# A change to a kernel

A Trainium2 kernel in raw Bass. Each change is traced through the code before it is run; then its result is given, and at the end why.

## The inputs

The reference program's inputs, by name, type and shape:

~~~text
L0_attn_out: float32 [16, 512, 128]
L0_attn_W_write: float32 [128, 128]
L0_attn_W_read: float32 [128, 128]
L0_attn_decay: float32 [2]
L0_attn_log_alpha: float32 [2]
L0_ffn_router_w: float32 [8, 128]
L0_ffn_w1: float32 [8, 256, 128]
L0_ffn_b1: float32 [8, 256]
L0_ffn_w2: float32 [8, 128, 256]
L0_ffn_b2: float32 [8, 128]
L0_c: float32 [16, 128]
L0_wmod: float32 [128, 768]
~~~

## The kernel

This version passes the check below. Parts that the changes do not touch are left out, as marked.

~~~python
from contextlib import ExitStack
import concourse.bass as bass
from concourse import mybir
F32 = mybir.dt.float32
F32R = mybir.dt.float32r
U32 = mybir.dt.uint32
ALU = mybir.AluOpType
ACT = mybir.ActivationFunctionType
P = 128
EPS = 1e-5
GATE_FLOOR = 0.25
E_CONST = 2.718281828459045
SA, CA, GA, SB, CB, GB = range(6)
HALVES = 2
class Batch:
    def __init__(self, pair, k=0):
        self.n = pair * 2 + k
        self.par = k % 2
        self.half = pair + k // 2
    def next(self):
        later = Batch(0, 0)
        later.n, later.par, later.half = self.n + 1, 1 - self.par, self.half + self.par
        return later
def wait(engine, semaphore, value):
    if isinstance(value, int) and value <= 0:
        return
    engine.wait_ge(semaphore, value)
def stand_alone(engine, passed):
    engine.sem_inc(passed, 1)
def adaln_retention_moe(nc, x, w_write, w_read, decay, log_alpha, router_w, w1, b1, w2, b2, c, wmod, out):
    B, T, D = x.shape
    H = decay.shape[0]
    DH = D // H
    E, F = b1.shape
    NC = T // P
    NM = 6
    EH = E * HALVES
    assert D == P and F == HALVES * P and T == 512 and H == 2 and EH == 16 and B % 2 == 0
    LAST = (B - 4) // 2
    PIECES = 4
    EP = E // PIECES
    combine_dram = nc.dram_tensor("combine_rows", [2, NC, E, P], F32, kind="Internal").ap()
    with ExitStack() as ctx:
        def sb(name, shape, dt=F32):
            return ctx.enter_context(nc.sbuf_tensor(name, shape, dt))
        def psum(name, shape):
            return ctx.enter_context(nc.psum_tensor(name, shape, F32))
        def sem(name):
            return ctx.enter_context(nc.semaphore(name))
        ident = sb("ident", [P, P])
# ... lines 51 to 55 left out
        lag = sb("lag", [P, NC * P])
        steps = sb("steps", [P, 3 * P])
        back = sb("back", [P, 3 * DH])
        expert_ids = sb("expert_ids", [P, NC, E])
        same_head = sb("same_head", [P, 3, P])
        mask = sb("mask", [P, H, NC * P])
        wk_decay = sb("wk_decay", [P, 3, P])
        rk_decay = sb("rk_decay", [P, 3 * P])
        decay_all = sb("decay_all", [P, H])
        decay_row = sb("decay_row", [P, 1])
        alpha_row = sb("alpha_row", [P, 1])
        dtmp = sb("dtmp", [P, 4, 3])
        gelu_warm = sb("gelu_warm", [P, 3])
        loggam = sb("loggam", [P, 3])
        chunk_decay = sb("chunk_decay", [P, 1])
        c_sb = sb("c_sb", [B, P])
        silu_c = sb("silu_c", [B, 4, P])
        silu_ct = sb("silu_ct", [P, B])
        wmod_sb = sb("wmod_sb", [P, NM * P])
# ... lines 75 to 81 left out
        wwt = sb("wwt", [P, P])
        wrt = sb("wrt", [P, P])
        rwt = sb("rwt", [P, E])
        b1t = sb("b1t", [P, EH])
        b2t = sb("b2t", [P, E])
# ... lines 87 to 135 left out
        bank1 = psum("bank1", [P, T])
        bank2 = psum("bank2", [P, T])
        bank3 = psum("bank3", [P, T])
        N_SMALL = 6
        N_DECAY = 1 + 2 * H
        s_small = sem("small_loaded")
        s_c = sem("c_loaded")
        s_decay = sem("decay_loaded")
        w1_loaded = sem("w1_loaded")
        w2_loaded = sem("w2_loaded")
        x_loaded = [sem(f"x_loaded{i}") for i in range(2)]
        s_pool = sem("pool_const")
        s_act = sem("act_const")
        s_dve = sem("dve_const")
        s_dve0 = sem("dve_setup_steps")
        s_turn = sem("small_weights_turned")
        s_mask = sem("masks_ready")
        x_rows = x.rearrange("b (c p) d -> b p c d", p=P)
        out_rows = out.rearrange("b (c p) d -> b p c d", p=P)
        def chunks(ap):
            return ap.rearrange("p (c d) -> p c d", d=P)
# ... lines 157 to 176 left out
        h_ready = sem("h_ready")
# ... lines 178 to 212 left out
        y_added = sem("y_added")
        ROUTER_STEPS = 7
        START = 12
        PREPARE = ({11: (0, 1), 12: (2, 3), 14: (4, 5)}, {0: (6, 7)})
        def first(a):
            return isinstance(a.n, int) and a.n == 0
        def blocks_of(q):
            hi, lo = (w1_hi, w1_lo) if q < 4 else (w2_hi, w2_lo)
            es = slice(4 * (q % 4), 4 * (q % 4) + 4)
            return (ps_mid + ps_y)[q % 4], hi[:, es, :], lo[:, es, :]
        def run_slots(engine, slot):
            slot(None, None, Batch(0, 0), None, PREPARE[0])
            slot(None, Batch(0, 0), Batch(0, 1), None, PREPARE[1])
            slot(Batch(0, 0), Batch(0, 1), Batch(0, 2), None)
            for k in (1, 2):
                slot(Batch(0, k), Batch(0, k + 1), Batch(0, k + 2), Batch(0, k - 1))
            with engine.Fori(1, LAST, 1) as pair:
                for k in (1, 2):
                    slot(Batch(pair, k), Batch(pair, k + 1), Batch(pair, k + 2), Batch(pair, k - 1))
            slot(Batch(LAST, 1), Batch(LAST, 2), Batch(LAST, 3), Batch(LAST, 0))
            slot(Batch(LAST, 2), Batch(LAST, 3), None, Batch(LAST, 1))
            slot(Batch(LAST, 3), None, None, Batch(LAST, 2))
            slot(None, None, None, Batch(LAST, 3))
        with nc.Block() as block:
            @block.sync
            def _(sp):
                sp.dma_start(chunks(x_in[:, 0, :]), x_rows[0]).then_inc(x_loaded[0], 16)
                sp.dma_start(c_sb[:], c).then_inc(s_c, 16)
                sp.dma_start(wmod_sb[:], wmod).then_inc(s_small, 16)
                for dst, src in ((ww_sb, w_write), (wr_sb, w_read), (rw_sb, router_w), (b2_sb, b2)):
                    sp.dma_start(dst[:], src).then_inc(s_small, 16)
                sp.dma_start(b1_sb[:], b1.rearrange("e (a f) -> (e a) f", a=HALVES)).then_inc(s_small, 16)
                sp.dma_start(chunks(x_in[:, 1, :]), x_rows[1]).then_inc(x_loaded[1], 16)
                for q in range(4):
                    es = slice(4 * q, 4 * q + 4)
                    sp.dma_start(w1_raw[:, es, :],
                                 w1.rearrange("e (a f) h -> f (e a) h", a=HALVES)[:, es, :]).then_inc(w1_loaded, 16)
                for q in range(4):
                    es = slice(2 * q, 2 * q + 2)
                    sp.dma_start(w2_raw[:, es, :], w2.rearrange("e h f -> h e f")[:, es, :]).then_inc(w2_loaded, 16)
                def hold(semaphore, value):
                    wait(sp, semaphore, value)
                    stand_alone(sp, sp_passed)
                def load_x(a):
                    hold(x1_ready, a.n - 1)
                    sp.dma_start(chunks(x_in[:, a.par, :]), x_rows[a.n]).then_inc(x_loaded[a.par], 16)
                def store(f):
                    hold(out_ready, f.n + 1)
                    sp.dma_start(out_rows[f.n], chunks(out_sb[:, f.par, :])).then_inc(out_stored[f.par], 16)
                def spread_combine(a):
                    hold(combine_copied, a.n + 1)
                    for j in range(PIECES):
                        hold(combine_loaded[a.par][j], 16 * a.half)
                    sp.dma_start(combine_dram[a.par].rearrange("c e t -> (c e) t"),
                                 combine_t[:]).then_inc(combine_stored, 16)
                    hold(combine_stored, 16 * (a.n + 1))
                    hold(y_weighted, E * (a.n - 1))
                    for j in range(PIECES):
                        es = slice(j * EP, (j + 1) * EP)
                        sp.dma_start(combine_all[:, a.par, :, es, :],
                                     combine_dram[a.par, :, es, :].partition_broadcast(P)).then_inc(
                                         combine_loaded[a.par][j], 16)
                def slot(b, late, early, f, prepare={}):
                    if f is not None:
                        store(f)
                    if isinstance(late, Batch) and early is not None and not (isinstance(early.n, int) and early.n == B - 1):
                        load_x(early.next())
                    if late is not None:
                        spread_combine(late)
                run_slots(sp, slot)
                for i in range(2):
                    sp.wait_ge(out_stored[i], 16 * (B // 2))
            @block.tensor
            def _(pe):
                mm, turn = nc.tensor.matmul, nc.tensor.transpose
                def w1_block(m, k):
                    if k == 0:
                        if isinstance(m.n, int) and m.n == 0:
                            pe.wait_ge(weights_lo, 8)
                        pe.wait_ge(h2_hi_ready, m.n + 1)
                        pe.wait_ge(h2_lo_ready, m.n + 1)
                    wait(pe, g_hi_ready, EH * m.n + k - 1)
                    dst = ps_mid[k % 2][:]
                    mm(dst, w1_hi[:, k, :], h2_hi[:, m.par, :], start=True, stop=False)
                    mm(dst, w1_hi[:, k, :], h2_lo[:, m.par, :], start=False, stop=False)
                    mm(dst, w1_lo[:, k, :], h2_hi[:, m.par, :], start=False, stop=True).then_inc(mid_ready, 1)
# ... lines 299 to 307 left out
                def turn_four(dst, src, done):
                    for i in range(NC):
                        last = turn(dst[:, i * P:(i + 1) * P], src[:, i * P:(i + 1) * P], ident[:])
                    last.then_inc(done, 1)
                def turn_xhat(a):
                    pe.wait_ge(normalized[0], a.n + 1)
                    wait(pe, z_ready, a.n)
                    turn_four(bank0, xhat[:, 0, :], xhat_turned)
                def turn_ffn(f, late):
                    pe.wait_ge(f_scaled, f.n + 1)
                    if late is not None:
                        pe.wait_ge(values_copied, late.n + 1)
                    else:
                        pe.wait_ge(logits_copied, B)
                    turn_four(bank1, f_t, ffn_turned)
                def scores(a):
                    pe.wait_ge(h_ready, a.n + 1)
                    wait(pe, h2_hi_ready, a.n)
                    wait(pe, reads_copied, a.n)
                    for i in range(NC):
                        for h in range(H):
                            rows = slice(h * DH, (h + 1) * DH)
                            last = mm([bank2, bank3][h][:, i * P:(i + 1) * P], h_t[rows, i * P:(i + 1) * P],
                                      h_t[rows, i * P + 1:(i + 1) * P + 1], start=True, stop=True)
                    last.then_inc(scores_ready, 1)
                    for i in range(NC - 1):
                        last = turn(bank0[:, i * P:(i + 1) * P], h_t[:, i * P:(i + 1) * P], ident[:])
                    last.then_inc(wk_turned, 1)
                def values(a):
                    wait(pe, logits_copied, a.n)
                    for i in range(NC):
                        last = mm(bank1[:, i * P:(i + 1) * P], h_t[:, i * P + 1:(i + 1) * P + 1], wwt[:],
                                  start=True, stop=True)
                    last.then_inc(values_ready, 1)
                def updates(a):
                    pe.wait_ge(wk_scaled, a.n + 1)
                    pe.wait_ge(values_copied, a.n + 1)
                    pe.wait_ge(scores_masked, a.n + 1)
                    for i in range(NC - 1):
                        last = mm(bank2[:, i * P:(i + 1) * P], wk_g[:, i * P:(i + 1) * P], v_sb[:, i * P:(i + 1) * P],
                                  start=True, stop=True)
                    last.then_inc(updates_ready, 1)
# ... lines 350 to 361 left out
                def mix(a):
                    pe.wait_ge(reads_copied, a.n + 1)
                    mm(bank0[:], wrt[:], r_t[:], start=True, stop=True).then_inc(mixed_ready, 1)
                def turn_z(a):
                    pe.wait_ge(z_ready, a.n + 1)
                    wait(pe, out_ready, a.n - 1)
                    turn_four(bank1, z_t, z_turned)
                def turn_xhat2(a):
                    pe.wait_ge(normalized[1], a.n + 1)
                    turn_four(bank2, xhat[:, 1, :], xhat2_turned)
                def router(a):
                    pe.wait_ge(h2_ready, a.n + 1)
                    for i in range(NC):
                        last = mm(bank1[:, i * E:(i + 1) * E], h2[:, i * P:(i + 1) * P], rwt[:], start=True, stop=True)
                    last.then_inc(logits_ready, 1)
                def turn_combine(a, early):
                    pe.wait_ge(combine_ready, a.n + 1)
                    if early is not None:
                        pe.wait_ge(scores_masked, early.n + 1)
                    turn(bank3[0:NC * E, 0:P], combine[:].rearrange("p c e -> p (c e)"),
                         ident[:]).then_inc(combine_turned, 1)
                def turn_weights(q):
                    bank, _, _ = blocks_of(q)
                    pe.wait_ge(w1_loaded if q < 4 else w2_loaded, 64)
                    wait(pe, weights_lo, q - 3)
                    for j in range(4):
                        eh = 4 * (q % 4) + j
                        src = w1_raw[:, eh, :] if q < 4 else w2_raw[:, eh // 2, (eh % 2) * P:(eh % 2 + 1) * P]
                        last = turn(bank[:, j * P:(j + 1) * P], src, ident[:])
                    last.then_inc(weights_turned, 1)
                early_parts = {10: turn_xhat, 12: scores, 13: values}
                late_parts = {1: reads, 2: mix, 4: turn_z, 9: turn_xhat2, 11: router}
                def slot(b, late, early, f, prepare={}):
                    for k in range(EH):
                        for q in prepare.get(k, ()):
                            turn_weights(q)
                        if b is not None and k + 2 < EH:
                            w1_block(b, k + 2)
                        elif late is not None and b is not None and k + 2 >= EH:
                            w1_block(late, k + 2 - EH)
                        elif late is not None and b is None and k == START:
                            w1_block(late, 0)
                            w1_block(late, 1)
                        if late is not None and k in late_parts:
                            late_parts[k](late)
                        if early is not None and k in early_parts:
                            early_parts[k](early)
                        if late is not None and k == 14:
                            turn_combine(late, early)
                        if f is not None and k == 3:
                            turn_ffn(f, late)
                        if b is not None:
                            w2_block(b, k)
                        if early is not None and k == 15:
                            updates(early)
                pe.wait_ge(s_pool, 2)
                pe.wait_ge(s_small, 16 * N_SMALL)
                nc.tensor.transpose(bank2[:, 0:P], ww_sb[:], ident[:])
                nc.tensor.transpose(bank2[:, P:2 * P], wr_sb[:], ident[:])
                nc.tensor.transpose(bank2[:, 256:256 + E], rw_sb[:], ident[0:E, 0:E])
                nc.tensor.transpose(bank2[:, 272:272 + EH], b1_sb[:], ident[0:EH, 0:EH])
                nc.tensor.transpose(bank2[:, 288:288 + E], b2_sb[:], ident[0:E, 0:E]).then_inc(s_turn, 1)
                pe.wait_ge(s_dve, 3)
                nc.tensor.transpose(bank3[:, NM * B:(NM + 1) * B], silu_c[:, 3, :], ident[0:B, 0:B]).then_inc(s_turn, 1)
                pe.wait_ge(s_dve, 4)
                for j in range(NM):
                    last = nc.tensor.matmul(bank3[:, j * B:(j + 1) * B], wmod_sb[:, j * P:(j + 1) * P], silu_ct[:],
                                            start=True, stop=True)
                last.then_inc(s_turn, 1)
                run_slots(pe, slot)
            @block.scalar
            def _(act):
                def hidden(m, k):
                    s = EH * m.n + k
                    act.wait_ge(mid_ready, s + 1)
                    wait(act, g_lo_ready, s - 3)
                    nc.scalar.activation(g[:, k % 4, :], ps_mid[k % 2][:], ACT.Gelu,
                                         bias=b1t[:, k:k + 1]).then_inc(g_ready, 1)
                    wait(act, y_parts, s - 3)
                    nc.scalar.activation(g_hi[:, k % 4, :], ps_mid[k % 2][:], ACT.Gelu,
                                         bias=b1t[:, k:k + 1]).then_inc(g_hi_ready, 1)
                def modulated_h(a):
                    act.wait_ge(xhat_turned, a.n + 1)
                    act.wait_ge(cur_ready, a.n + 1)
                    wait(act, values_ready, a.n)
                    wait(act, rk_scaled, a.n)
                    wait(act, ga_h_ready, a.n)
                    nc.scalar.activation(h_t[:, 1:1 + T], bank0[:], ACT.Identity, bias=cur[:, a.par, SA:SA + 1],
                                         scale=cur[:, a.par, CA:CA + 1]).then_inc(h_ready, 1)
                def copy_values(a):
                    act.wait_ge(values_ready, a.n + 1)
                    wait(act, reads_ready, a.n)
                    nc.scalar.activation(v_sb[:], bank1[:], ACT.Copy).then_inc(values_copied, 1)
                def copy_reads(a):
                    act.wait_ge(reads_ready, a.n + 1)
                    wait(act, mixed_ready, a.n)
                    nc.scalar.activation(r_t[:], bank3[:], ACT.Copy).then_inc(reads_copied, 1)
                def modulated_h2(a):
# ... lines 460 to 467 left out
                def copy_combine(a):
                    act.wait_ge(combine_turned, a.n + 1)
                    wait(act, combine_stored, 16 * a.n)
                    nc.scalar.activation(combine_t[:], bank3[0:NC * E, 0:P], ACT.Copy).then_inc(combine_copied, 1)
                def weights_high(q):
                    bank, hi, _ = blocks_of(q)
                    act.wait_ge(weights_turned, q + 1)
                    nc.scalar.activation(hi, chunks(bank[:]), ACT.Copy).then_inc(weights_hi, 1)
                early_parts = {10: modulated_h, 13: copy_values}
                late_parts = {1: copy_reads, 9: modulated_h2, 14: copy_combine}
                def slot(b, late, early, f, prepare={}):
                    for k in range(EH):
                        for q in prepare.get(k, ()):
                            weights_high(q)
                        if b is not None and k + 2 < EH:
                            hidden(b, k + 2)
                        elif late is not None and b is not None and k + 2 >= EH:
                            hidden(late, k + 2 - EH)
                        elif late is not None and b is None and k == START:
                            hidden(late, 0)
                            hidden(late, 1)
                        if late is not None and k in late_parts:
                            late_parts[k](late)
                        if early is not None and k in early_parts:
                            early_parts[k](early)
                act.dma_start(decay_all[:], decay.partition_broadcast(P)).then_inc(s_decay, 16)
                for h in range(H):
                    rows = slice(h * DH, (h + 1) * DH)
                    act.dma_start(decay_row[rows, :], decay[h:h + 1].partition_broadcast(DH)).then_inc(s_decay, 16)
                    act.dma_start(alpha_row[rows, :], log_alpha[h:h + 1].partition_broadcast(DH)).then_inc(s_decay, 16)
                act.wait_ge(s_decay, 16 * N_DECAY)
                nc.scalar.activation(dtmp[:, 0, 0:H], decay_all[:], ACT.Exp, scale=-1.0)
                nc.scalar.activation(dtmp[:, 0, H:H + 1], decay_row[:], ACT.Exp, scale=-1.0)
                nc.scalar.activation(alpha_row[:], alpha_row[:], ACT.Exp).then_inc(s_act, 1)
                act.wait_ge(s_c, 16)
                nc.scalar.activation(silu_c[:, 0, :], c_sb[:], ACT.Exp, scale=-1.0).then_inc(s_act, 1)
                act.wait_ge(s_dve, 1)
                nc.scalar.activation(loggam[:], dtmp[:, 2, :], ACT.Ln).then_inc(s_act, 1)
                act.wait_ge(s_act, 3)
                act.wait_ge(s_dve, 2)
                for h in range(H):
                    nc.scalar.activation(mask[:, h, :], lag[:], ACT.Exp, scale=loggam[:, h:h + 1]).then_inc(s_act, 1)
                act.wait_ge(s_pool, 4)
                for h in range(H):
                    nc.scalar.activation(wk_decay[:, :, h * DH:(h + 1) * DH],
                                         back[:].rearrange("p (a b) -> p a b", a=3), ACT.Exp,
                                         scale=loggam[:, h:h + 1])
                nc.scalar.activation(rk_decay[:], steps[:], ACT.Exp, scale=loggam[:, H:H + 1])
                nc.scalar.activation(chunk_decay[:], loggam[:, H:H + 1], ACT.Exp, scale=float(P)).then_inc(s_act, 1)
                nc.scalar.activation(gelu_warm[:], loggam[:], ACT.Gelu)
                run_slots(act, slot)
            @block.vector
            def _(dve):
                tt, ts, stt = nc.vector.tensor_tensor, nc.vector.tensor_scalar, nc.vector.scalar_tensor_tensor
                def split(m, k):
                    s = EH * m.n + k
                    dve.wait_ge(g_hi_ready, s + 1)
                    wait(dve, y_parts, s - 3)
                    tt(g_lo[:, k % 4, :], g[:, k % 4, :], g_hi[:, k % 4, :].bitcast(F32),
                       ALU.subtract).then_inc(g_lo_ready, 1)
# ... lines 528 to 534 left out
                def statistics(a, which, src):
                    for i in range(NC):
                        last = nc.vector.bn_stats(stats[:, which, i, :], src[:, i * P:(i + 1) * P])
                    last.then_inc(ln_stats[which], 1)
# ... lines 539 to 545 left out
                def start(a):
                    dve.wait_ge(x_loaded[a.par], 16 * (a.half + 1))
                    statistics(a, 0, x_in[:, a.par, :])
                    aggregate(a, 0)
                def pick_modulation(a):
                    if first(a):
                        modulation()
                    wait(dve, z_ready, a.n - 1)
                    nc.vector.tensor_copy(cur[:, a.par, :], mods[:, a.n, :]).then_inc(cur_ready, 1)
                def mask_scores(a):
                    dve.wait_ge(scores_ready, a.n + 1)
                    if first(a):
                        dve.wait_ge(s_mask, H)
                        dve.wait_ge(s_act, 6)
                    wait(dve, reads_ready, a.n)
                    tt(kept[:, 0, :], bank2[:], mask[:, 0, :], ALU.mult)
                    tt(kept[:, 1, :], bank3[:], mask[:, 1, :], ALU.mult).then_inc(scores_masked, 1)
                def scale_wk(a):
                    dve.wait_ge(wk_turned, a.n + 1)
                    wait(dve, updates_ready, a.n)
                    tt(chunks(wk_g[:]), chunks(bank0[:, 0:3 * P]), wk_decay[:], ALU.mult).then_inc(wk_scaled, 1)
# ... lines 567 to 575 left out
                def gate_mixed(a):
                    dve.wait_ge(mixed_ready, a.n + 1)
                    dve.wait_ge(ga_h_ready, a.n + 1)
                    wait(dve, z_turned, a.n)
                    stt(out=z_t[:], in0=bank0[:], scalar=cur[:, a.par, GA:GA + 1], in1=ga_h[:], op0=ALU.mult,
                        op1=ALU.add).then_inc(z_ready, 1)
                def residual(a):
                    dve.wait_ge(z_turned, a.n + 1)
                    tt(x1[:, a.par, :], x_in[:, a.par, :], bank1[:], ALU.add).then_inc(x1_ready, 1)
                    dve.wait_ge(x1_ready, a.n + 1)
                    statistics(a, 1, x1[:, a.par, :])
                def aggregate_x1(a):
                    aggregate(a, 1)
# ... lines 589 to 628 left out
                def scale_ffn(f):
                    dve.wait_ge(y_added, (E - 1) * (f.n + 1))
                    ts(f_t[:], y_sum[:], mods[:, f.n, GB:GB + 1], None, ALU.mult).then_inc(f_scaled, 1)
                def finish(f):
                    dve.wait_ge(ffn_turned, f.n + 1)
                    wait(dve, out_stored[f.par], 16 * f.half)
                    tt(out_sb[:, f.par, :], x1[:, f.par, :], bank1[:], ALU.add).then_inc(out_ready, 1)
                def modulation():
                    dve.wait_ge(s_turn, 2)
                    nc.vector.tensor_copy(silu_ct[:], bank3[:, NM * B:(NM + 1) * B]).then_inc(s_dve, 1)
                    nc.vector.tensor_copy(wwt[:], bank2[:, 0:P])
                    nc.vector.tensor_scalar(wrt[:], bank2[:, P:2 * P], alpha_row[:], None, ALU.mult)
                    nc.vector.tensor_copy(rwt[:], bank2[:, 256:256 + E])
                    nc.vector.tensor_copy(b1t[:], bank2[:, 272:272 + EH])
                    nc.vector.tensor_copy(b2t[:], bank2[:, 288:288 + E])
                    dve.wait_ge(s_turn, 3)
                    nc.vector.tensor_copy(mods[:].rearrange("p b j -> p j b"),
                                          bank3[:, 0:NM * B].rearrange("p (j b) -> p j b", j=NM)).then_inc(s_dve0, 1)
                    dve.wait_ge(s_dve0, 5)
                    for j in (CA, CB):
                        nc.vector.tensor_scalar(mods[:, :, j], mods[:, :, j], 1.0, None, ALU.add)
                    gates = ((0, GA), (1, GB))
                    for i, j in gates:
                        nc.vector.tensor_scalar(gate_tmp[:, i, 0, :], mods[:, :, j], -1.0, None, ALU.mult)
                        last = nc.vector.tensor_scalar(gate_tmp[:, i, 1, :], mods[:, :, j], 0.0, 2.0, ALU.is_ge, ALU.mult)
                    last.then_inc(s_dve0, 1)
                    dve.wait_ge(s_dve0, 6)
                    for i, j in gates:
                        last = nc.vector.tensor_tensor(gate_tmp[:, i, 2, :], gate_tmp[:, i, 0, :], mods[:, :, j], ALU.max)
                    last.then_inc(s_dve0, 1)
                    dve.wait_ge(s_dve0, 7)
                    for i, j in gates:
                        last = nc.vector.tensor_scalar(gate_tmp[:, i, 3, :], gate_tmp[:, i, 2, :], GATE_FLOOR, None, ALU.max)
                    last.then_inc(s_dve0, 1)
                    dve.wait_ge(s_dve0, 8)
                    for i, j in gates:
                        last = nc.vector.scalar_tensor_tensor(out=mods[:, :, j], in0=gate_tmp[:, i, 1, :], scalar=-1.0,
                                                              in1=gate_tmp[:, i, 3, :], op0=ALU.add, op1=ALU.mult)
                    last.then_inc(s_dve0, 1)
                    dve.wait_ge(s_dve0, 9)
                def weights_low(q):
                    bank, hi, lo = blocks_of(q)
                    dve.wait_ge(weights_hi, q + 1)
                    tt(lo, chunks(bank[:]), hi.bitcast(F32), ALU.subtract).then_inc(weights_lo, 1)
                early_parts = {1: start, 9: pick_modulation, 13: mask_scores, 14: scale_wk, 15: states}
                late_parts = {2: gate_mixed, 4: residual, 5: aggregate_x1, 11: route, 12: route_indices, 13: route_end}
                def slot(b, late, early, f, prepare={}):
                    for k in range(EH):
                        for q in prepare.get(k, ()):
                            weights_low(q)
                        if b is not None and k + 1 < EH:
                            split(b, k + 1)
                        elif late is not None and k + 1 == EH:
                            split(late, 0)
                        if f is not None and k == 0:
                            weigh(f, E - 1)
                        if b is not None and k % 2 == 0 and k:
                            weigh(b, k // 2 - 1)
                        if f is not None and k == 2:
                            scale_ffn(f)
                        if late is not None and k in late_parts:
                            late_parts[k](late)
                        if early is not None and k in early_parts:
                            early_parts[k](early)
                        if f is not None and k == 3:
                            finish(f)
                nc.vector.memset(h_t[:, 0:1], 0.0)
                nc.vector.memset(same_head[:], 0.0).then_inc(s_dve0, 1)
                dve.wait_ge(s_dve0, 1)
                for h in range(H):
                    nc.vector.memset(same_head[h * DH:(h + 1) * DH, :, h * DH:(h + 1) * DH], 1.0)
                dve.wait_ge(s_act, 1)
                nc.vector.tensor_scalar(dtmp[:, 1, :], dtmp[:, 0, :], 1.0, None, ALU.add).then_inc(s_dve0, 1)
                dve.wait_ge(s_dve0, 2)
                nc.vector.reciprocal(dtmp[:, 2, :], dtmp[:, 1, :]).then_inc(s_dve, 1)
                dve.wait_ge(s_pool, 3)
                nc.vector.tensor_scalar(lag[:], lag[:], 0.0, None, ALU.max).then_inc(s_dve, 1)
                dve.wait_ge(s_act, 2)
                nc.vector.tensor_scalar(silu_c[:, 1, :], silu_c[:, 0, :], 1.0, None, ALU.add).then_inc(s_dve0, 1)
                dve.wait_ge(s_dve0, 3)
                nc.vector.reciprocal(silu_c[:, 2, :], silu_c[:, 1, :]).then_inc(s_dve0, 1)
                dve.wait_ge(s_dve0, 4)
                nc.vector.tensor_tensor(silu_c[:, 3, :], silu_c[:, 2, :], c_sb[:], ALU.mult).then_inc(s_dve, 1)
                run_slots(dve, slot)
            @block.gpsimd
            def _(pool):
                def normalize(a, which, src, turned):
                    pool.wait_ge(ln_moments[which], a.n + 1)
                    nc.gpsimd.tensor_tensor(var_eps[:, which, :], moments[:, which, :, 1], eps_tile[:],
                                            ALU.add).then_inc(eps_added[which], 1)
# ... lines 719 to 730 left out
                def split_h2(a):
                    pool.wait_ge(h2_hi_ready, a.n + 1)
                    wait(pool, mid_ready, EH * (a.n - 1))
                    nc.gpsimd.tensor_tensor(h2_lo[:, a.par, :], h2[:], h2_hi[:, a.par, :].bitcast(F32),
                                            ALU.subtract).then_inc(h2_lo_ready, 1)
                def scale_h(a):
                    pool.wait_ge(h_ready, a.n + 1)
                    if first(a):
                        pool.wait_ge(s_act, 6)
                    wait(pool, reads_ready, a.n)
                    wait(pool, z_ready, a.n)
                    nc.gpsimd.tensor_tensor(rk_g[:], h_t[:, 1 + P:1 + T], rk_decay[:], ALU.mult).then_inc(rk_scaled, 1)
                    nc.gpsimd.tensor_scalar(ga_h[:], h_t[:, 1:1 + T], cur[:, a.par, GA:GA + 1], 0.0, ALU.mult,
                                            ALU.add).then_inc(ga_h_ready, 1)
                def exp_gap(a):
                    pool.wait_ge(gap_ready, a.n + 1)
                    wait(pool, combine_ready, a.n)
                    nc.gpsimd.tensor_tensor(gap_exp[:], e_base[:], gap[:], ALU.pow).then_inc(gap_exp_ready, 1)
# ... lines 749 to 757 left out
                def slot(b, late, early, f, prepare={}):
                    for k in range(EH):
                        if f is not None and k == 0:
                            add_y(f, E - 1)
                        if b is not None and k % 2 == 0 and k >= 4:
                            add_y(b, k // 2 - 1)
                        if early is not None and k == 1:
                            normalize(early, 0, x_in[:, early.par, :], xhat_turned)
                        if late is not None and k == 5:
                            normalize(late, 1, x1[:, late.par, :], xhat2_turned)
                        if late is not None and k == 9:
                            split_h2(late)
                        if late is not None and k == 11:
                            exp_gap(late)
                        if early is not None and k == 11:
                            scale_h(early)
# ... lines 774 to 786 left out
                               allow_small_or_imprecise_dtypes=True)
                nc.gpsimd.iota(expert_ids[:], pattern=[[0, NC], [1, E]], base=0, channel_multiplier=0,
                               allow_small_or_imprecise_dtypes=True).then_inc(s_pool, 1)
                for h in range(H):
                    pool.wait_ge(s_act, 4 + h)
                    nc.gpsimd.affine_select(out=mask[:, h, :], in_=mask[:, h, :], compare_op=ALU.is_gt, fill=0.0,
                                            base=0, pattern=[[0, NC], [1, P]], channel_multiplier=-1).then_inc(s_mask, 1)
                run_slots(pool, slot)
_INS = ["L0_attn_out", "L0_attn_W_write", "L0_attn_W_read", "L0_attn_decay", "L0_attn_log_alpha",
        "L0_ffn_router_w", "L0_ffn_w1", "L0_ffn_b1", "L0_ffn_w2", "L0_ffn_b2", "L0_c", "L0_wmod"]
def kernel(**inputs):
# ... lines 798 to 802 left out
    for name in _INS:
        a = np.ascontiguousarray(inputs[name])
        arrays[f"in_{name}"] = a
        args.append(nc.dram_tensor(f"in_{name}", a.shape, mybir.dt.from_np(a.dtype), kind="ExternalInput").ap())
    shape = inputs["L0_attn_out"].shape
    out = nc.dram_tensor("out_0", shape, F32, kind="ExternalOutput").ap()
# ... lines 809 to 812 left out
~~~

## The check

Each version is built for the chip and then run in the instruction-level simulator with its race detector on. The run must end, and the outputs must be finite and agree with the reference within bounds. A version can fail by a data race, a semaphore race, a deadlock, NaN or inf, wrong values, a read of memory that it has not written, or a refusal by the build. The simulator fills memory that was never written with NaN and refuses most reads of bytes that still belong to an earlier tile.

## Change 1, to the kernel above

~~~diff
--- before.py
+++ after.py
@@ -136,17 +136,26 @@
         bank1 = psum("bank1", [P, T])
         bank2 = psum("bank2", [P, T])
         bank3 = psum("bank3", [P, T])
-        N_SMALL = 6
+        N_SMALL = 5
         N_DECAY = 1 + 2 * H
         s_small = sem("small_loaded")
         s_c = sem("c_loaded")
+        s_wmod = sem("wmod_loaded")
         s_decay = sem("decay_loaded")
         w1_loaded = sem("w1_loaded")
         w2_loaded = sem("w2_loaded")
         x_loaded = [sem(f"x_loaded{i}") for i in range(2)]
         s_pool = sem("pool_const")
-        s_act = sem("act_const")
-        s_dve = sem("dve_const")
+        exp_c_ready = sem("exp_c_ready")
+        exp_decay_ready = sem("exp_decay_ready")
+        log_gamma_ready = sem("log_gamma_ready")
+        mask_powers = sem("mask_powers")
+        powers_ready = sem("powers_ready")
+        silu_ready = sem("silu_ready")
+        silu_copied = sem("silu_copied")
+        gamma_ready = sem("gamma_ready")
+        lag_clipped = sem("lag_clipped")
+        small_ready = sem("small_weights_ready")
         s_dve0 = sem("dve_setup_steps")
         s_turn = sem("small_weights_turned")
         s_mask = sem("masks_ready")
@@ -213,7 +222,7 @@
         y_added = sem("y_added")
         ROUTER_STEPS = 7
         START = 12
-        PREPARE = ({11: (0, 1), 12: (2, 3), 14: (4, 5)}, {0: (6, 7)})
+        PREPARE = ({12: (0,), 13: (1,), 15: (2,)}, {4: (3, 4), 5: (5, 6), 6: (7,)})
         def first(a):
             return isinstance(a.n, int) and a.n == 0
         def blocks_of(q):
@@ -236,9 +245,14 @@
         with nc.Block() as block:
             @block.sync
             def _(sp):
+                sp.dma_start(c_sb[:], c).then_inc(s_c, 16)
                 sp.dma_start(chunks(x_in[:, 0, :]), x_rows[0]).then_inc(x_loaded[0], 16)
-                sp.dma_start(c_sb[:], c).then_inc(s_c, 16)
-                sp.dma_start(wmod_sb[:], wmod).then_inc(s_small, 16)
+                sp.dma_start(wmod_sb[:], wmod).then_inc(s_wmod, 16)
+                sp.dma_start(decay_all[:], decay.partition_broadcast(P)).then_inc(s_decay, 16)
+                for h in range(H):
+                    rows = slice(h * DH, (h + 1) * DH)
+                    sp.dma_start(decay_row[rows, :], decay[h:h + 1].partition_broadcast(DH)).then_inc(s_decay, 16)
+                    sp.dma_start(alpha_row[rows, :], log_alpha[h:h + 1].partition_broadcast(DH)).then_inc(s_decay, 16)
                 for dst, src in ((ww_sb, w_write), (wr_sb, w_read), (rw_sb, router_w), (b2_sb, b2)):
                     sp.dma_start(dst[:], src).then_inc(s_small, 16)
                 sp.dma_start(b1_sb[:], b1.rearrange("e (a f) -> (e a) f", a=HALVES)).then_inc(s_small, 16)
@@ -287,7 +301,7 @@
                 mm, turn = nc.tensor.matmul, nc.tensor.transpose
                 def w1_block(m, k):
                     if k == 0:
-                        if isinstance(m.n, int) and m.n == 0:
+                        if first(m):
                             pe.wait_ge(weights_lo, 8)
                         pe.wait_ge(h2_hi_ready, m.n + 1)
                         pe.wait_ge(h2_lo_ready, m.n + 1)
@@ -334,6 +348,8 @@
                         last = turn(bank0[:, i * P:(i + 1) * P], h_t[:, i * P:(i + 1) * P], ident[:])
                     last.then_inc(wk_turned, 1)
                 def values(a):
+                    if first(a):
+                        pe.wait_ge(small_ready, 1)
                     wait(pe, logits_copied, a.n)
                     for i in range(NC):
                         last = mm(bank1[:, i * P:(i + 1) * P], h_t[:, i * P + 1:(i + 1) * P + 1], wwt[:],
@@ -393,8 +409,6 @@
                 late_parts = {1: reads, 2: mix, 4: turn_z, 9: turn_xhat2, 11: router}
                 def slot(b, late, early, f, prepare={}):
                     for k in range(EH):
-                        for q in prepare.get(k, ()):
-                            turn_weights(q)
                         if b is not None and k + 2 < EH:
                             w1_block(b, k + 2)
                         elif late is not None and b is not None and k + 2 >= EH:
@@ -406,6 +420,8 @@
                             late_parts[k](late)
                         if early is not None and k in early_parts:
                             early_parts[k](early)
+                        for q in prepare.get(k, ()):
+                            turn_weights(q)
                         if late is not None and k == 14:
                             turn_combine(late, early)
                         if f is not None and k == 3:
@@ -415,19 +431,20 @@
                         if early is not None and k == 15:
                             updates(early)
                 pe.wait_ge(s_pool, 2)
+                pe.wait_ge(silu_ready, 1)
+                nc.tensor.transpose(bank3[:, NM * B:(NM + 1) * B], silu_c[:, 3, :], ident[0:B, 0:B]).then_inc(s_turn, 1)
+                pe.wait_ge(s_wmod, 16)
+                pe.wait_ge(silu_copied, 1)
+                for j in range(NM):
+                    last = nc.tensor.matmul(bank3[:, j * B:(j + 1) * B], wmod_sb[:, j * P:(j + 1) * P], silu_ct[:],
+                                            start=True, stop=True)
+                last.then_inc(s_turn, 1)
                 pe.wait_ge(s_small, 16 * N_SMALL)
                 nc.tensor.transpose(bank2[:, 0:P], ww_sb[:], ident[:])
                 nc.tensor.transpose(bank2[:, P:2 * P], wr_sb[:], ident[:])
                 nc.tensor.transpose(bank2[:, 256:256 + E], rw_sb[:], ident[0:E, 0:E])
                 nc.tensor.transpose(bank2[:, 272:272 + EH], b1_sb[:], ident[0:EH, 0:EH])
                 nc.tensor.transpose(bank2[:, 288:288 + E], b2_sb[:], ident[0:E, 0:E]).then_inc(s_turn, 1)
-                pe.wait_ge(s_dve, 3)
-                nc.tensor.transpose(bank3[:, NM * B:(NM + 1) * B], silu_c[:, 3, :], ident[0:B, 0:B]).then_inc(s_turn, 1)
-                pe.wait_ge(s_dve, 4)
-                for j in range(NM):
-                    last = nc.tensor.matmul(bank3[:, j * B:(j + 1) * B], wmod_sb[:, j * P:(j + 1) * P], silu_ct[:],
-                                            start=True, stop=True)
-                last.then_inc(s_turn, 1)
                 run_slots(pe, slot)
             @block.scalar
             def _(act):
@@ -448,6 +465,21 @@
                     wait(act, ga_h_ready, a.n)
                     nc.scalar.activation(h_t[:, 1:1 + T], bank0[:], ACT.Identity, bias=cur[:, a.par, SA:SA + 1],
                                          scale=cur[:, a.par, CA:CA + 1]).then_inc(h_ready, 1)
+                    if first(a):
+                        decay_powers()
+                def decay_powers():
+                    act.wait_ge(log_gamma_ready, 1)
+                    act.wait_ge(lag_clipped, 1)
+                    for h in range(H):
+                        nc.scalar.activation(mask[:, h, :], lag[:], ACT.Exp, scale=loggam[:, h:h + 1]).then_inc(mask_powers, 1)
+                    act.wait_ge(s_pool, 4)
+                    for h in range(H):
+                        nc.scalar.activation(wk_decay[:, :, h * DH:(h + 1) * DH],
+                                             back[:].rearrange("p (a b) -> p a b", a=3), ACT.Exp,
+                                             scale=loggam[:, h:h + 1])
+                    nc.scalar.activation(rk_decay[:], steps[:], ACT.Exp, scale=loggam[:, H:H + 1])
+                    nc.scalar.activation(chunk_decay[:], loggam[:, H:H + 1], ACT.Exp,
+                                         scale=float(P)).then_inc(powers_ready, 1)
                 def copy_values(a):
                     act.wait_ge(values_ready, a.n + 1)
                     wait(act, reads_ready, a.n)
@@ -477,44 +509,28 @@
                 late_parts = {1: copy_reads, 9: modulated_h2, 14: copy_combine}
                 def slot(b, late, early, f, prepare={}):
                     for k in range(EH):
-                        for q in prepare.get(k, ()):
-                            weights_high(q)
                         if b is not None and k + 2 < EH:
                             hidden(b, k + 2)
                         elif late is not None and b is not None and k + 2 >= EH:
                             hidden(late, k + 2 - EH)
                         elif late is not None and b is None and k == START:
+                            nc.scalar.activation(gelu_warm[:], loggam[:], ACT.Gelu)
                             hidden(late, 0)
                             hidden(late, 1)
                         if late is not None and k in late_parts:
                             late_parts[k](late)
                         if early is not None and k in early_parts:
                             early_parts[k](early)
-                act.dma_start(decay_all[:], decay.partition_broadcast(P)).then_inc(s_decay, 16)
-                for h in range(H):
-                    rows = slice(h * DH, (h + 1) * DH)
-                    act.dma_start(decay_row[rows, :], decay[h:h + 1].partition_broadcast(DH)).then_inc(s_decay, 16)
-                    act.dma_start(alpha_row[rows, :], log_alpha[h:h + 1].partition_broadcast(DH)).then_inc(s_decay, 16)
+                        for q in prepare.get(k, ()):
+                            weights_high(q)
+                act.wait_ge(s_c, 16)
+                nc.scalar.activation(silu_c[:, 0, :], c_sb[:], ACT.Exp, scale=-1.0).then_inc(exp_c_ready, 1)
                 act.wait_ge(s_decay, 16 * N_DECAY)
                 nc.scalar.activation(dtmp[:, 0, 0:H], decay_all[:], ACT.Exp, scale=-1.0)
                 nc.scalar.activation(dtmp[:, 0, H:H + 1], decay_row[:], ACT.Exp, scale=-1.0)
-                nc.scalar.activation(alpha_row[:], alpha_row[:], ACT.Exp).then_inc(s_act, 1)
-                act.wait_ge(s_c, 16)
-                nc.scalar.activation(silu_c[:, 0, :], c_sb[:], ACT.Exp, scale=-1.0).then_inc(s_act, 1)
-                act.wait_ge(s_dve, 1)
-                nc.scalar.activation(loggam[:], dtmp[:, 2, :], ACT.Ln).then_inc(s_act, 1)
-                act.wait_ge(s_act, 3)
-                act.wait_ge(s_dve, 2)
-                for h in range(H):
-                    nc.scalar.activation(mask[:, h, :], lag[:], ACT.Exp, scale=loggam[:, h:h + 1]).then_inc(s_act, 1)
-                act.wait_ge(s_pool, 4)
-                for h in range(H):
-                    nc.scalar.activation(wk_decay[:, :, h * DH:(h + 1) * DH],
-                                         back[:].rearrange("p (a b) -> p a b", a=3), ACT.Exp,
-                                         scale=loggam[:, h:h + 1])
-                nc.scalar.activation(rk_decay[:], steps[:], ACT.Exp, scale=loggam[:, H:H + 1])
-                nc.scalar.activation(chunk_decay[:], loggam[:, H:H + 1], ACT.Exp, scale=float(P)).then_inc(s_act, 1)
-                nc.scalar.activation(gelu_warm[:], loggam[:], ACT.Gelu)
+                nc.scalar.activation(alpha_row[:], alpha_row[:], ACT.Exp).then_inc(exp_decay_ready, 1)
+                act.wait_ge(gamma_ready, 1)
+                nc.scalar.activation(loggam[:], dtmp[:, 2, :], ACT.Ln).then_inc(log_gamma_ready, 1)
                 run_slots(act, slot)
             @block.vector
             def _(dve):
@@ -552,11 +568,13 @@
                         modulation()
                     wait(dve, z_ready, a.n - 1)
                     nc.vector.tensor_copy(cur[:, a.par, :], mods[:, a.n, :]).then_inc(cur_ready, 1)
+                    if first(a):
+                        small_weights()
                 def mask_scores(a):
                     dve.wait_ge(scores_ready, a.n + 1)
                     if first(a):
                         dve.wait_ge(s_mask, H)
-                        dve.wait_ge(s_act, 6)
+                        dve.wait_ge(powers_ready, 1)
                     wait(dve, reads_ready, a.n)
                     tt(kept[:, 0, :], bank2[:], mask[:, 0, :], ALU.mult)
                     tt(kept[:, 1, :], bank3[:], mask[:, 1, :], ALU.mult).then_inc(scores_masked, 1)
@@ -635,13 +653,6 @@
                     tt(out_sb[:, f.par, :], x1[:, f.par, :], bank1[:], ALU.add).then_inc(out_ready, 1)
                 def modulation():
                     dve.wait_ge(s_turn, 2)
-                    nc.vector.tensor_copy(silu_ct[:], bank3[:, NM * B:(NM + 1) * B]).then_inc(s_dve, 1)
-                    nc.vector.tensor_copy(wwt[:], bank2[:, 0:P])
-                    nc.vector.tensor_scalar(wrt[:], bank2[:, P:2 * P], alpha_row[:], None, ALU.mult)
-                    nc.vector.tensor_copy(rwt[:], bank2[:, 256:256 + E])
-                    nc.vector.tensor_copy(b1t[:], bank2[:, 272:272 + EH])
-                    nc.vector.tensor_copy(b2t[:], bank2[:, 288:288 + E])
-                    dve.wait_ge(s_turn, 3)
                     nc.vector.tensor_copy(mods[:].rearrange("p b j -> p j b"),
                                           bank3[:, 0:NM * B].rearrange("p (j b) -> p j b", j=NM)).then_inc(s_dve0, 1)
                     dve.wait_ge(s_dve0, 5)
@@ -666,6 +677,13 @@
                                                               in1=gate_tmp[:, i, 3, :], op0=ALU.add, op1=ALU.mult)
                     last.then_inc(s_dve0, 1)
                     dve.wait_ge(s_dve0, 9)
+                def small_weights():
+                    dve.wait_ge(s_turn, 3)
+                    nc.vector.tensor_copy(wwt[:], bank2[:, 0:P])
+                    nc.vector.tensor_scalar(wrt[:], bank2[:, P:2 * P], alpha_row[:], None, ALU.mult)
+                    nc.vector.tensor_copy(rwt[:], bank2[:, 256:256 + E])
+                    nc.vector.tensor_copy(b1t[:], bank2[:, 272:272 + EH])
+                    nc.vector.tensor_copy(b2t[:], bank2[:, 288:288 + E]).then_inc(small_ready, 1)
                 def weights_low(q):
                     bank, hi, lo = blocks_of(q)
                     dve.wait_ge(weights_hi, q + 1)
@@ -674,8 +692,6 @@
                 late_parts = {2: gate_mixed, 4: residual, 5: aggregate_x1, 11: route, 12: route_indices, 13: route_end}
                 def slot(b, late, early, f, prepare={}):
                     for k in range(EH):
-                        for q in prepare.get(k, ()):
-                            weights_low(q)
                         if b is not None and k + 1 < EH:
                             split(b, k + 1)
                         elif late is not None and k + 1 == EH:
@@ -688,27 +704,32 @@
                             scale_ffn(f)
                         if late is not None and k in late_parts:
                             late_parts[k](late)
-                        if early is not None and k in early_parts:
+                        if early is not None and k in early_parts and not (k == 1 and first(early)):
                             early_parts[k](early)
                         if f is not None and k == 3:
                             finish(f)
+                        for q in prepare.get(k, ()):
+                            weights_low(q)
                 nc.vector.memset(h_t[:, 0:1], 0.0)
                 nc.vector.memset(same_head[:], 0.0).then_inc(s_dve0, 1)
                 dve.wait_ge(s_dve0, 1)
                 for h in range(H):
                     nc.vector.memset(same_head[h * DH:(h + 1) * DH, :, h * DH:(h + 1) * DH], 1.0)
-                dve.wait_ge(s_act, 1)
+                dve.wait_ge(exp_c_ready, 1)
+                nc.vector.tensor_scalar(silu_c[:, 1, :], silu_c[:, 0, :], 1.0, None, ALU.add).then_inc(s_dve0, 1)
+                dve.wait_ge(s_dve0, 2)
+                nc.vector.reciprocal(silu_c[:, 2, :], silu_c[:, 1, :]).then_inc(s_dve0, 1)
+                dve.wait_ge(s_dve0, 3)
+                nc.vector.tensor_tensor(silu_c[:, 3, :], silu_c[:, 2, :], c_sb[:], ALU.mult).then_inc(silu_ready, 1)
+                start(Batch(0, 0))
+                dve.wait_ge(s_turn, 1)
+                nc.vector.tensor_copy(silu_ct[:], bank3[:, NM * B:(NM + 1) * B]).then_inc(silu_copied, 1)
+                dve.wait_ge(exp_decay_ready, 1)
                 nc.vector.tensor_scalar(dtmp[:, 1, :], dtmp[:, 0, :], 1.0, None, ALU.add).then_inc(s_dve0, 1)
-                dve.wait_ge(s_dve0, 2)
-                nc.vector.reciprocal(dtmp[:, 2, :], dtmp[:, 1, :]).then_inc(s_dve, 1)
+                dve.wait_ge(s_dve0, 4)
+                nc.vector.reciprocal(dtmp[:, 2, :], dtmp[:, 1, :]).then_inc(gamma_ready, 1)
                 dve.wait_ge(s_pool, 3)
-                nc.vector.tensor_scalar(lag[:], lag[:], 0.0, None, ALU.max).then_inc(s_dve, 1)
-                dve.wait_ge(s_act, 2)
-                nc.vector.tensor_scalar(silu_c[:, 1, :], silu_c[:, 0, :], 1.0, None, ALU.add).then_inc(s_dve0, 1)
-                dve.wait_ge(s_dve0, 3)
-                nc.vector.reciprocal(silu_c[:, 2, :], silu_c[:, 1, :]).then_inc(s_dve0, 1)
-                dve.wait_ge(s_dve0, 4)
-                nc.vector.tensor_tensor(silu_c[:, 3, :], silu_c[:, 2, :], c_sb[:], ALU.mult).then_inc(s_dve, 1)
+                nc.vector.tensor_scalar(lag[:], lag[:], 0.0, None, ALU.max).then_inc(lag_clipped, 1)
                 run_slots(dve, slot)
             @block.gpsimd
             def _(pool):
@@ -733,10 +754,16 @@
                     wait(pool, mid_ready, EH * (a.n - 1))
                     nc.gpsimd.tensor_tensor(h2_lo[:, a.par, :], h2[:], h2_hi[:, a.par, :].bitcast(F32),
                                             ALU.subtract).then_inc(h2_lo_ready, 1)
+                def triangle():
+                    for h in range(H):
+                        pool.wait_ge(mask_powers, h + 1)
+                        nc.gpsimd.affine_select(out=mask[:, h, :], in_=mask[:, h, :], compare_op=ALU.is_gt, fill=0.0,
+                                                base=0, pattern=[[0, NC], [1, P]], channel_multiplier=-1).then_inc(s_mask, 1)
                 def scale_h(a):
                     pool.wait_ge(h_ready, a.n + 1)
                     if first(a):
-                        pool.wait_ge(s_act, 6)
+                        triangle()
+                        pool.wait_ge(powers_ready, 1)
                     wait(pool, reads_ready, a.n)
                     wait(pool, z_ready, a.n)
                     nc.gpsimd.tensor_tensor(rk_g[:], h_t[:, 1 + P:1 + T], rk_decay[:], ALU.mult).then_inc(rk_scaled, 1)
@@ -787,10 +814,7 @@
                                allow_small_or_imprecise_dtypes=True)
                 nc.gpsimd.iota(expert_ids[:], pattern=[[0, NC], [1, E]], base=0, channel_multiplier=0,
                                allow_small_or_imprecise_dtypes=True).then_inc(s_pool, 1)
-                for h in range(H):
-                    pool.wait_ge(s_act, 4 + h)
-                    nc.gpsimd.affine_select(out=mask[:, h, :], in_=mask[:, h, :], compare_op=ALU.is_gt, fill=0.0,
-                                            base=0, pattern=[[0, NC], [1, P]], channel_multiplier=-1).then_inc(s_mask, 1)
+                pool.wait_ge(s_pool, 4)
                 run_slots(pool, slot)
 _INS = ["L0_attn_out", "L0_attn_W_write", "L0_attn_W_read", "L0_attn_decay", "L0_attn_log_alpha",
         "L0_ffn_router_w", "L0_ffn_w1", "L0_ffn_b1", "L0_ffn_w2", "L0_ffn_b2", "L0_c", "L0_wmod"]
~~~

### Trace

1. Hunks in order.
- Semaphores: `N_SMALL` 6 to 5; `s_wmod` and `small_ready` are new; `s_act` and `s_dve` are split into nine named semaphores.
- `PREPARE`: the weight turns are spread differently over slots 0 and 1.
- sync: `c` is loaded first, `wmod` counts on `s_wmod`, and the decay loads move here.
- PE: `first(m)` in `w1_block`; `values` waits `small_ready`; `turn_weights` moves after the early parts; the setup turns `silu_c` into bank3, runs the modulation matmuls into bank3, then turns the small weights into bank2.
- ACT: `decay_powers` runs inside the first `modulated_h`; `weights_high` and `gelu_warm` move.
- DVE: `small_weights` is cut out of `modulation` and runs after `cur_ready`; `start(Batch(0, 0))` runs in the setup; setup order changes; `weights_low` moves.
- Pool: `triangle` runs in `scale_h`; a wait on `s_pool` 4 stands before `run_slots`.

2. Do the DMA counts agree? `s_small` now receives four loop loads plus `b1_sb`, so 5 × 16 = 80 = 16 * `N_SMALL`. `s_decay` receives 1 + 2·2 = 5 loads, 80, and ACT waits for 80. `s_wmod` has one load and a wait for 16. `c_sb` is read by ACT after `s_c` 16, and DVE reads it behind `exp_c_ready`. These counts close at full totals, as the Trainium skill's DMA page on semaphore increments of 16 demands.

3. Does `s_dve0` still step correctly? The `same_head` memset gives 1, the silu add 2 (wait 2), the reciprocal 3 (wait 3), the `dtmp` add 4 (wait 4). Then `modulation` gives 5 on `mods` and waits 5, followed by 6, 7, 8, 9. Each read of a fresh DVE result stands behind its wait, and every value has one incrementing instruction.

4. Can the setup lock up? PE waits `s_pool` 2, then `silu_ready`, which needs only `exp_c_ready` and `s_dve0`. DVE then runs `start(Batch(0, 0))`, which needs `x_loaded[0]` 16; `aggregate` is partly left out. DVE waits `s_turn` 1, given by the `silu_c` turn, and copies `silu_ct`; PE proceeds on `silu_copied`. ACT waits `gamma_ready`, which DVE gives after `exp_decay_ready`. Pool waits on its own `s_pool` 4. No cycle shows. The k == 1 `start` of batch 0 is skipped, so `ln_stats` is not counted twice.

5. Do the first-slot waits cycle? ACT at k = 10 increments `h_ready`, then waits `log_gamma_ready` and `lag_clipped`, both from the setup. It increments `mask_powers` to 2, and `powers_ready` to 1. Pool at k = 11 waits `h_ready` 1, `mask_powers` 1 and 2, then `powers_ready`. DVE at k = 13 waits `s_mask` 2 and `powers_ready`. PE at k = 13 waits `small_ready`, which DVE gives at k = 9. All advance.

6. Weight turns. Slot 0: PE turns block 0 after `scores` at k = 12, block 1 after `values` at k = 13, block 2 at k = 15 before `updates`. ACT takes block 1 after `copy_values`, and DVE after `mask_scores`. Slot 1, k = 4: PE runs `turn_z`, then blocks 3 and 4; block 4 waits `weights_lo` 1. Blocks 5, 6 and 7 wait 2, 3 and 4. DVE runs `residual(0)`, needing `z_turned` 1 which PE gave earlier, and then block 3 brings `weights_lo` to 4. `weights_lo` reaches 8 at k = 6, before `w1_block(late, 0)` at k = 12. The turned blocks go to `ps_mid` and `ps_y`, with no other printed user yet. No cycle here.

7. Who reads the small weights, and behind which wait? `wwt` is read in `values`, after `small_ready` 1. `wrt`, `rwt` and the first ACT read of `b1t` (through `mid_ready`) follow PE past that wait. `alpha_row` is read by DVE in `small_weights` after `exp_decay_ready`. `gelu_warm` reads `loggam` after ACT has passed `log_gamma_ready`. The destinations are covered.

8. Are the sources in PSUM also covered until they are read? `small_weights` reads `bank2[:, 0:P]`, `bank2[:, P:2 * P]`, and columns 256 to 296. The next writer of bank2 is `scores(0)` at k = 12:
`[bank2, bank3][h][:, i * P:(i + 1) * P]`, `start=True`.
With h = 0 and i = 0..3 it covers columns 0 to 511, all the small weights. Its waits for a.n = 0 are `pe.wait_ge(h_ready, 1)`; `wait(pe, h2_hi_ready, 0)` and `wait(pe, reads_copied, 0)` return at once.

9. Does `h_ready` 1 imply that the five copies are done? `modulated_h(0)` waits `xhat_turned` 1 and `cur_ready` 1; its other three waits are for 0. `cur_ready` is incremented by `tensor_copy(cur[:, a.par, :], mods[:, a.n, :])`, and only after that instruction does DVE reach `small_weights()`. Before the change these copies stood in `modulation()`, ahead of `cur_ready`, and that carried the order. `xhat_turned` comes from PE's `turn_xhat(0)`, which waits `normalized[0]`, fed by the early `start`; nothing printed in that chain follows the five copies.

10. Does another wait between bank2's readers and `scores(0)` close it? PE's `pe.wait_ge(small_ready, 1)` stands in `values`, k = 13, one step after `scores` at k = 12. `s_turn` 3 orders the transposes before the copies, not the copies before the next matmuls. The DVE path copy `cur` → five bank2 reads and the path copy `cur` → ACT `h_t` → PE matmul into bank2 are parallel. Thus the first matmul with h = 0 can overwrite `ww_sb`'s transpose while DVE reads bank2. The Trainium skill's PSUM page also says that TensorE and VectorE on one bank and quadrant at once raise a collision.

11. Is bank3 caught likewise? `mods` is copied from bank3 in `modulation`, before `cur_ready`, and `silu_ct` is copied before `silu_copied`. Both lie ahead of `h_ready`, so bank3 is ordered. `mask[:, h, :]` passes from ACT through `mask_powers` to Pool and through `s_mask` to DVE. `rk_decay` is behind `powers_ready`; `chunk_decay` and `wk_decay` are behind it on DVE too.

12. Weighing: counts, setup handshakes and weight turns hold. The one missing order is between DVE's reads of bank2 in `small_weights` and PE's writes of bank2 in `scores(0)`. It is a missing order on every run, early in slot 0; wrong values would follow only if timing lets the overwrite win. The forecast is a data race on bank2.

Verdict before the run: it fails with a data race (chance of passing: 4 in 100).

### Result

The version failed with a data race.

~~~text
PsumBankConflict: PSUM bank conflict (core 0): PE WRITE(bank2) and the earlier DVE READ(bank2) both use PSUM bank 6, partitions 0-31, and nothing orders them: the earlier instruction is DVE instruction #38 and engine PE is only synchronized with DVE instructions through #33.
Prior Instruction I-3157 : DVE TensorCopy out=[dt.float32@b2t_set:[[8, 128], [1, 8]]] in=[dt.float32@bank2_set+288:[[512, 128], [1, 8]]]  update:S[small_weights_ready]++1
Current Instruction I-332 :  PE Matmult wait:S[h_ready]>=1 out=[dt.float32@bank2_set:[[512, 128], [1, 128]]] in=[dt.float32@h_t_set+1:[[513, 64], [1, 128]], dt.float32@h_t_set:[[513, 64], [1, 128]]] start_tensor_calc=True stop_tensor_calc=True tile_size=(64, 128) tile_position=(0, 0) 
~~~

## Trying a fix

Steps 8 to 10 found this fault. The PE matmul behind `h_ready` >= 1 writes bank2 (PSUM bank 6) against DVE instruction #38, the `b2t` copy, with only #33 ordered. The `small_ready` wait belongs in `scores`, ahead of that first overwrite; `values` follows it.

~~~diff
--- before.py
+++ after.py
@@ -336,4 +336,6 @@
                     turn_four(bank1, f_t, ffn_turned)
                 def scores(a):
+                    if first(a):
+                        pe.wait_ge(small_ready, 1)
                     pe.wait_ge(h_ready, a.n + 1)
                     wait(pe, h2_hi_ready, a.n)
@@ -349,6 +351,4 @@
                     last.then_inc(wk_turned, 1)
                 def values(a):
-                    if first(a):
-                        pe.wait_ge(small_ready, 1)
                     wait(pe, logits_copied, a.n)
                     for i in range(NC):
~~~

`small_ready` is incremented by the fifth copy, so PE cannot write bank2 before all five reads end. DVE needs only `s_turn` 3 for them, given in PE's setup, so the moved wait closes no cycle. `values(0)` still runs after it and stays covered. No count changes. The remaining risk is a second fault that the first one hid, in the reordered setup or in left-out lines. Chance of passing: 87 in 100.

The patched version passed the check.

The pass confirms the moved wait, in the simulator; the patched version was not run on a chip. The message has PE ordered with DVE's instructions through #33, not with #33 alone as the try says. The patch cures the fault and keeps what the change set out to do. The five reads can no longer overlap the first `scores`. Its matmuls into bank3 and its `h_t` turns into bank0 do not need the order themselves, but they already stand behind the first bank2 matmul on PE's queue. Calling `small_weights` ahead of the first `cur_ready` increment would also mend it, but `modulated_h` would then have to wait for the five copies.

## Why change 1 failed

The deciding rule is the check's: two engines on one PSUM bank and the same partitions need an order, even where they share no bytes. The Trainium skill's PSUM page states it per bank and quadrant. Before the change, the reads stood in `modulation()`, ahead of `cur_ready`, and `modulated_h` and `h_ready` carried that order to `scores`. A chip could be harmed if timing lets the two meet: a collision error, wrong reads or overwritten weights (not run).

The trace in hindsight. Steps 8 to 10 decided it, and they hold: `h_ready` does not cover the moved reads, and the wait in `values` comes too late on PE. The pass with that wait ahead of `scores` bears them out.

Step 12 has two false statements. "early in slot 0": `scores(0)` stands at k = 12 of 0 to 15. "wrong values would follow only if timing lets the overwrite win": the skill's PSUM page says colliding reads mostly return wrong data even at disjoint columns, as in the pair that the message names.

The `aggregate` part of step 4, the `ps_y` users in step 6, the reader of `b2t` under step 7's "The destinations are covered" and the reader of `chunk_decay` in step 11 rested on left-out lines; the patched version supports them in the simulator only.

To carry over. When PSUM reads are moved past the increment that used to order them, find the next access by another engine to that bank in the same 32-partition quadrants, and check that its wait covers the last moved read, even where the columns differ. A wait one function later on the same queue does not protect the earlier write.
